# Earlier attention-score matmuls and row maxima in the steady-state turns, and the last batch's normalisation divided between ScalarE and VectorE

A Trainium2 kernel in raw Bass, reviewed for correctness before it was run.

## The reference

~~~python
import numpy as np
import jax
import jax.numpy as jnp
def _softmax(x, axis=-1):
    return jax.nn.softmax(x, axis=axis)
def _gelu(x):
    return jax.nn.gelu(x, approximate=True)
def _silu(x):
    return jax.nn.silu(x)
def _sigmoid(x):
    return jax.nn.sigmoid(x)
def _layernorm(x, axis=-1, eps=1e-05):
    m = jnp.mean(x, axis=axis, keepdims=True)
    v = jnp.var(x, axis=axis, keepdims=True)
    return (x - m) / jnp.sqrt(v + eps)
def _scatter_add(tgt, idx, src, axis=0):
    return tgt.at[idx].add(src)
def _segment_sum(src, seg, n):
    return jax.ops.segment_sum(src, seg, n)
kernel_name = 'mk_recurrent_d1_jaxref_r8_d90832'
def setup_inputs(seed: int=0):
    np.random.seed(seed)
    _w = jnp.asarray
    def _L0_attn_setup():
        import jax, jax.numpy as jnp
        import numpy as np
        HID = 128
        RATIO = 4
        SELECT_K = 64
        WINDOW = 32
        N_HEADS = 16
        SCALE = 1.0 / np.sqrt(HID // N_HEADS)
        def _adjust(t, L):
            cur = t.shape[1]
            if cur < L:
                return jnp.pad(t, ((0, 0), (0, L - cur), (0, 0)))
            return t[:, :L]
        def _attend(x, Wq, bq, Wk, bk, Wv, bv):
            q = x @ Wq + bq
            k = x @ Wk + bk
            v = x @ Wv + bv
            s = jnp.einsum('...qd,...kd->...qk', q, k) * SCALE
            p = jax.nn.softmax(s, axis=-1)
            return jnp.einsum('...qk,...kd->...qd', p, v)
        key = jax.random.key(seed)
        ks = jax.random.split(key, 12)
        std = 0.02
        d = {'hidden_states': jax.random.normal(ks[0], (4, 512, HID), jnp.float32), 'Wq': jax.random.normal(ks[1], (HID, HID), jnp.float32) * std, 'bq': jnp.zeros((HID,), jnp.float32), 'Wk': jax.random.normal(ks[2], (HID, HID), jnp.float32) * std, 'bk': jnp.zeros((HID,), jnp.float32), 'Wv': jax.random.normal(ks[3], (HID, HID), jnp.float32) * std, 'bv': jnp.zeros((HID,), jnp.float32), 'Wo': jax.random.normal(ks[4], (3 * HID, HID), jnp.float32) * std, 'bo': jnp.zeros((HID,), jnp.float32), 'Wg': jax.random.normal(ks[5], (HID, 3), jnp.float32) * std, 'bg': jnp.zeros((3,), jnp.float32), 'Wc': jax.random.normal(ks[6], (RATIO * HID, HID), jnp.float32) * std, 'bc': jnp.zeros((HID,), jnp.float32), 'Ws': jax.random.normal(ks[7], (HID, 1), jnp.float32) * std, 'bs': jnp.zeros((1,), jnp.float32)}
        return d
    _L0_attn_in = _L0_attn_setup()
    def _L0_ffn_setup():
        import jax, jax.numpy as jnp
        import numpy as np
        HEADS = 8
        DIM = 128
        DIM_KEY = 64
        NUM_KEYS = 32
        TOPK = 16
        key = jax.random.key(seed)
        k1, k2, k3, k4, k5 = jax.random.split(key, 5)
        b, n = (4, 256)
        x = jax.random.normal(k1, (b, n, DIM), dtype=jnp.float32)
        Wq = jax.random.normal(k2, (2 * HEADS * DIM_KEY, DIM), dtype=jnp.float32) * 0.02
        keys = jax.random.normal(k3, (HEADS, NUM_KEYS, 2, DIM_KEY), dtype=jnp.float32)
        W_down = jax.random.normal(k4, (8192, DIM), dtype=jnp.float32)
        W_up = jax.random.normal(k5, (8192, DIM), dtype=jnp.float32)
        return {'x': x, 'Wq': Wq, 'keys': keys, 'W_down': W_down, 'W_up': W_up}
    _L0_ffn_in = _L0_ffn_setup()
    _d = {'L0_attn_hidden_states': _L0_attn_in['hidden_states'], 'L0_attn_Wq': _L0_attn_in['Wq'], 'L0_attn_bq': _L0_attn_in['bq'], 'L0_attn_Wk': _L0_attn_in['Wk'], 'L0_attn_bk': _L0_attn_in['bk'], 'L0_attn_Wv': _L0_attn_in['Wv'], 'L0_attn_bv': _L0_attn_in['bv'], 'L0_attn_Wo': _L0_attn_in['Wo'], 'L0_attn_bo': _L0_attn_in['bo'], 'L0_attn_Wg': _L0_attn_in['Wg'], 'L0_attn_bg': _L0_attn_in['bg'], 'L0_attn_Wc': _L0_attn_in['Wc'], 'L0_attn_bc': _L0_attn_in['bc'], 'L0_attn_Ws': _L0_attn_in['Ws'], 'L0_attn_bs': _L0_attn_in['bs'], 'L0_ffn_Wq': _L0_ffn_in['Wq'], 'L0_ffn_keys': _L0_ffn_in['keys'], 'L0_ffn_W_down': _L0_ffn_in['W_down'], 'L0_ffn_W_up': _L0_ffn_in['W_up']}
    _x0 = _d['L0_attn_hidden_states']
    _d['L0_attn_hidden_states'] = jax.random.normal(jax.random.fold_in(jax.random.key(seed), 1), (8, 512, 128), dtype=_x0.dtype)
    del _x0
    return _d
def reference(L0_attn_hidden_states, L0_attn_Wq, L0_attn_bq, L0_attn_Wk, L0_attn_bk, L0_attn_Wv, L0_attn_bv, L0_attn_Wo, L0_attn_bo, L0_attn_Wg, L0_attn_bg, L0_attn_Wc, L0_attn_bc, L0_attn_Ws, L0_attn_bs, L0_ffn_Wq, L0_ffn_keys, L0_ffn_W_down, L0_ffn_W_up):
    def _L0_attn_ref(hidden_states, Wq, bq, Wk, bk, Wv, bv, Wo, bo, Wg, bg, Wc, bc, Ws, bs):
        import jax, jax.numpy as jnp
        import numpy as np
        HID = 128
        RATIO = 4
        SELECT_K = 64
        WINDOW = 32
        N_HEADS = 16
        SCALE = 1.0 / np.sqrt(HID // N_HEADS)
        def _adjust(t, L):
            cur = t.shape[1]
            if cur < L:
                return jnp.pad(t, ((0, 0), (0, L - cur), (0, 0)))
            return t[:, :L]
        def _attend(x, Wq, bq, Wk, bk, Wv, bv):
            q = x @ Wq + bq
            k = x @ Wk + bk
            v = x @ Wv + bv
            s = jnp.einsum('...qd,...kd->...qk', q, k) * SCALE
            p = jax.nn.softmax(s, axis=-1)
            return jnp.einsum('...qk,...kd->...qd', p, v)
        B, L, H = hidden_states.shape
        gates = jax.nn.sigmoid(hidden_states @ Wg + bg)
        gates = gates / (gates.sum(-1, keepdims=True) + 1e-06)
        pad_c = -L % RATIO
        xc = jnp.pad(hidden_states, ((0, 0), (0, pad_c), (0, 0)))
        blocks = xc.reshape(B, -1, RATIO * H)
        compressed = blocks @ Wc + bc
        comp_out = _adjust(_attend(compressed, Wq, bq, Wk, bk, Wv, bv), L)
        k_eff = min(SELECT_K, L)
        scores = (hidden_states @ Ws + bs)[..., 0]
        _, idx = jax.lax.top_k(scores, k_eff)
        idx = jnp.sort(idx, axis=-1)
        selected = jnp.take_along_axis(hidden_states, idx[..., None], axis=1)
        sel_out = _adjust(_attend(selected, Wq, bq, Wk, bk, Wv, bv), L)
        W = min(WINDOW, L)
        pad_w = -L % W
        xw = jnp.pad(hidden_states, ((0, 0), (0, pad_w), (0, 0)))
        Lp = xw.shape[1]
        starts = np.arange(0, Lp - W + 1, W // 2)
        widx = starts[:, None] + np.arange(W)
        win = xw[:, widx]
        win_ctx = _attend(win, Wq, bq, Wk, bk, Wv, bv)
        win_out = _adjust(win_ctx.reshape(B, -1, H), L)
        combined = jnp.concatenate([comp_out * gates[..., 0:1], sel_out * gates[..., 1:2], win_out * gates[..., 2:3]], axis=-1)
        out = combined @ Wo + bo
        out = out * 0.5 + hidden_states * 0.5
        mu = out.mean(-1, keepdims=True)
        var = out.var(-1, keepdims=True)
        return (out - mu) * jax.lax.rsqrt(var + 1e-06)
    def _L0_ffn_ref(x, Wq, keys, W_down, W_up):
        import jax, jax.numpy as jnp
        import numpy as np
        HEADS = 8
        DIM = 128
        DIM_KEY = 64
        NUM_KEYS = 32
        TOPK = 16
        b, n, d = x.shape
        q = (x @ Wq.T).reshape(b, n, 2, HEADS, DIM_KEY).transpose(2, 0, 1, 3, 4)
        sim = jnp.einsum('pbnhd,hkpd->pbnhk', q, keys)
        sx, ix = jax.lax.top_k(sim[0], TOPK)
        sy, iy = jax.lax.top_k(sim[1], TOPK)
        all_scores = (sx[..., :, None] + sy[..., None, :]).reshape(b, n, HEADS, TOPK * TOPK)
        scores, pk_indices = jax.lax.top_k(all_scores, TOPK)
        wd = W_down[pk_indices]
        wu = W_up[pk_indices]
        h = jnp.einsum('bnd,bnhkd->bnhk', x, wd)
        h = jax.nn.gelu(h, approximate=False)
        h = h * jax.nn.softmax(scores, axis=-1)
        return jnp.einsum('bnhk,bnhkd->bnd', h, wu)
    x = L0_attn_hidden_states
    xn = _layernorm(x, axis=-1)
    s = _L0_attn_ref(xn, L0_attn_Wq, L0_attn_bq, L0_attn_Wk, L0_attn_bk, L0_attn_Wv, L0_attn_bv, L0_attn_Wo, L0_attn_bo, L0_attn_Wg, L0_attn_bg, L0_attn_Wc, L0_attn_bc, L0_attn_Ws, L0_attn_bs)
    g = _silu(_L0_ffn_ref(xn, L0_ffn_Wq, L0_ffn_keys, L0_ffn_W_down, L0_ffn_W_up))
    x = x + s * g
    return x
_drawn_inputs = setup_inputs
def setup_inputs(seed=0):
    import zlib
    import numpy as np
    out = dict(_drawn_inputs(seed))
    spreads = {'L0_attn_bq': (0.0, 0.8),
     'L0_attn_bk': (0.0, 0.8),
     'L0_attn_bv': (0.0, 0.8),
     'L0_attn_bo': (0.0, 0.1),
     'L0_attn_bg': (0.0, 0.8),
     'L0_attn_bc': (0.0, 0.8)}
    factors = {'L0_attn_Wq': 8.0,
     'L0_attn_Wk': 8.0,
     'L0_attn_Wv': 8.0,
     'L0_attn_Wo': 6.203,
     'L0_attn_Wg': 8.0,
     'L0_attn_Wc': 8.0,
     'L0_attn_Ws': 8.0}
    for name, (base, spread) in spreads.items():
        noise = np.random.default_rng([zlib.crc32(name.encode()), seed]).standard_normal(out[name].shape)
        drawn = base * np.exp(spread * noise) if base else spread * noise
        out[name] = jnp.asarray(drawn.astype(out[name].dtype))
    for name, factor in factors.items():
        out[name] = (out[name] * factor).astype(out[name].dtype)
    return out
~~~

## The kernel before

This version passed the check below.

Parts that the change does not touch are left out, as marked.

~~~python
from contextlib import ExitStack
import concourse.bass as bass
from concourse import mybir
from concourse.alu_op_type import AluOpType as ALU
F32 = mybir.dt.float32
BF16 = mybir.dt.bfloat16
ACT = mybir.ActivationFunctionType
AX_X = mybir.AxisListType.X
P = 128
RATIO = 4
SELECT_K = 64
WINDOW = 32
STEP_W = WINDOW // 2
N_HEADS = 16
COMP, SEL, WIN = range(3)
HEADS = 8
KEYS = 32
DKEY = 64
TOPK = 16
VECS = 2 * HEADS
SLOTS = 22
PAIRS = [(5, 0), (6, 0), (7, 0), (0, 7), (0, 6), (0, 5), (0, 4), (0, 3), (0, 2), (0, 1), (2, 0),
# ... lines 23 to 26 left out
CANDS = len(PAIRS)
THIRDS = CANDS - 1 - 2 * SLOTS
TWO = 2 * CANDS
# ... lines 30 to 49 left out
OUT_SCALE = 2 * 1e5
OWN = 64.0
TAKEN = -1e30
NO_SCORE = -3.3e38
STRUCK = -1e38
SPILL = 1e37
HALF_V = VECS // 2
HALF_H = HEADS // 2
TIES = VECS
def program(nc, x, wq, bq, wk, bk, wv, bv, wo, bo, wg, bg, wc, bc, ws, bs,
            ffn_wq, ffn_keys, ffn_down, ffn_up, out):
    B, L, D = x.shape
    assert D == P and L % P == 0 and B % 2 == 0
    TB = L // P
    TILES = B * TB
    BLOCKS = L // RATIO
    WPT = P // WINDOW
    WKEYS = STEP_W * (WPT - 1) + WINDOW
    WTOK = STEP_W * WPT * (TB - 1) + WKEYS
    CS = BLOCKS + SELECT_K
    LAST = 2
    SCALE = float((D // N_HEADS) ** -0.5)
    HK = HEADS * KEYS
    assert TB == 4 and BLOCKS == P and TB * WKEYS + CS <= 512 and 2 * HK <= 512
    ctx = ExitStack()
    with ctx:
        def sb(name, shape, dt=F32):
            return ctx.enter_context(nc.sbuf_tensor(name, shape, dt))
        def bank(name):
            return ctx.enter_context(nc.psum_tensor(name, [P, 512], F32))
        def sem(name):
            return ctx.enter_context(nc.semaphore(name))
# ... lines 82 to 91 left out
        last_c, last_f = sim_bank
        last_out = [out_bank, t_bank]
        ident = sb("ident", [P, P])
        ones_row = sb("ones_row", [1, TB * P])
# ... lines 96 to 172 left out
        spare = sb("spare", [P, TB, D])
        sq2, var2, rstd2, nmr2 = (sb(n, [P, TB]) for n in ("sq2", "var2", "rstd2", "nmr2"))
        s_norm = [sb(f"s_norm{i}", [P, TB, D]) for i in range(2)]
        top = [sb(f"top{i}", [P, VECS, TOPK]) for i in range(3)]
        above = sb("above", [P, VECS, KEYS], BF16)
# ... lines 178 to 199 left out
        st2 = sb("st2", [P, TB, 6])
        mv2 = sb("mv2", [P, TB, 2])
        c_sb = sb("c_sb", [TWO, L])
        actT = sb("actT", [TWO, L])
# ... lines 204 to 212 left out
        FWQ_DMAS, ZW_DMAS, DOWN_DMAS, LATE_DMAS = 2, 2 + 4, 2, 9 + 1 + 1
# ... lines 214 to 240 left out
        last_past, last_square, last_kept, last_wgt, blocks_scaled = (
            sem(n) for n in ("last_past", "last_square", "last_kept", "last_wgt", "blocks_scaled"))
        late_act, last_act, last_norm, last_step, last_done = (
            sem(n) for n in ("late_act", "last_act", "last_norm", "last_step", "last_done"))
        last_moments = [sem("last_moments0"), sem("last_moments1")]
        act_done, f_ready, tanh_done, f_out = sem("act_done"), sem("f_ready"), sem("tanh_done"), sem("f_out")
        sel_step, rankT_ready, rankT_out, pick_done = (
# ... lines 248 to 257 left out
        X_PARTS = [(0, 1), (1, 2), (2, 4), (4, B)]
        NORM_GROUPS = [(0, 1), (1, 2), (2, 4), (4, 6), (6, B)]
        POOL_NORMS = [1, 2, 4, 6]
        ACT_NORMS = [3, 5, 7]
        assert sorted([0] + POOL_NORMS + ACT_NORMS) == list(range(B))
        M_UNITS = 11
# ... lines 264 to 273 left out
        CONSTS, PLACES = 5 + WPT, 4
# ... lines 275 to 325 left out
        def _(pool):
# ... lines 327 to 400 left out
            def past_of(n):
# ... lines 402 to 404 left out
                nc.gpsimd.tensor_tensor(past[:, :, :], gap[n % 4][:, :, :],
                                        last8[n % 2][:, :, 7:8].to_broadcast([P, HEADS, CANDS]),
                                        ALU.subtract).then_inc(past_done, 1)
            def count_matrix():
                pool.wait_ge(ahead_done, 1)
# ... lines 410 to 474 left out
            def norm2(b):
                pool.wait_ge(squares2, b + 1)
                nc.gpsimd.tensor_scalar(var2[:, :], sq2[:, :], 1.0 / D, 4e-6, ALU.mult, ALU.add).then_inc(norm2_step, 1)
                pool.wait_ge(norm2_step, b + 1)
                nc.gpsimd.tensor_tensor(rstd2[:, :], var2[:, :], neg_half[:, 0:TB], ALU.pow).then_inc(norm2_ready, 1)
            def gate_silu(b):
                pool.wait_ge(f_out, b + 1)
# ... lines 482 to 484 left out
            def gate_attention(b):
                pool.wait_ge(y_step, 2 * b + 1)
                pool.wait_ge(s_done, b + 1)
                if b >= 1:
                    pool.wait_ge(y_done, b)
                nc.gpsimd.tensor_tensor(y3[:, :, :], y1[:, :, :], s_norm[b % 2][:, :, :],
                                        ALU.mult).then_inc(y_step, 1)
            def add_input(b):
# ... lines 493 to 496 left out
            def turn(n):
# ... lines 498 to 522 left out
                elif n < TILES - 1:
# ... lines 524 to 530 left out
                    if b >= 2:
                        add_input(b - 2)
                else:
                    past_of(n - 2)
                    weigh(n - 4)
# ... lines 536 to 571 left out
            def last_variances(k):
                t = slice(LAST * k, LAST * k + LAST)
                pool.wait_ge(last_moments[k], 2)
                nc.gpsimd.tensor_scalar(var2[:, t], mv2[:, t, 1], 1.0, 4e-6, ALU.mult, ALU.add).then_inc(last_moments[k], 1)
                pool.wait_ge(last_moments[k], 3)
                nc.gpsimd.tensor_tensor(rstd2[:, t], var2[:, t], neg_half[:, t], ALU.pow).then_inc(last_moments[k], 1)
            late_product()
            pool.wait_ge(s_done, B - 1)
# ... lines 580 to 583 left out
        def _(act):
# ... lines 585 to 642 left out
            for b in range(B):
                act.wait_ge(xt_full, b + 1)
                if b == 0:
                    nc.scalar.activation(xT_all[:, 0:P], scratch[0][:, 0:P], ACT.Copy).then_inc(xt_first, 1)
                    nc.scalar.activation(xT_all[:, P:L], scratch[0][:, P:L], ACT.Copy).then_inc(xt_out, 1)
                else:
                    nc.scalar.activation(xT_all[:, bass.ts(b, L)], scratch[b % 2][:, :], ACT.Copy).then_inc(xt_out, 1)
                if b == 0:
# ... lines 651 to 698 left out
            def unit(b, k, outs):
                act.wait_ge(unit_full, m_unit(b, k) + 1)
                for dst, cols, bias, scale in outs:
                    src = scratch[m_unit(b, k) % 2][0:dst.shape[0], cols:cols + dst.shape[1]]
                    if bias is None:
                        last = nc.scalar.activation(dst, src, ACT.Copy)
                    else:
                        last = nc.scalar.activation(dst, src, ACT.Identity, bias=bias[:, 0:1], scale=scale)
                last.then_inc(unit_out, 1)
# ... lines 708 to 713 left out
            def norm_attention(b):
# ... lines 715 to 717 left out
                for j in range(TB):
                    last = nc.scalar.activation(s_norm[b % 2][:, j, :], out_bank[:, bass.ts(j, D)], ACT.Copy,
                                                scale=rstd2[:, j:j + 1])
                last.then_inc(s_done, 1)
            def weights_out(b):
# ... lines 723 to 759 left out
            def last_tanh(k):
# ... lines 761 to 763 left out
                t = slice(LAST * k, LAST * k + LAST)
                f_v = (last_f if k else f_bank)[:, :].rearrange("p (t d) -> p t d", t=TB)[:, t, :]
                nc.scalar.activation(tanh_f[:, t, :], f_v, ACT.Tanh, scale=0.5).then_inc(f_out, 1)
            def last_norms(k):
                act.wait_ge(last_moments[k], 5)
                for j in range(LAST * k, LAST * k + LAST):
                    half = nc.scalar.activation(s_norm[(B - 1) % 2][:, j, :], last_out[k][:, bass.ts(j, D)], ACT.Identity,
                                                bias=nmr2[:, j:j + 1], scale=rstd2[:, j:j + 1])
                half.then_inc(last_norm, 1)
            def window_exps(b, tiles=range(TB)):
                act.wait_ge(max_done, b + 1)
# ... lines 775 to 796 left out
            def pick_matrix(b):
                if b == 0:
                    act.wait_ge(rankT_out, 1)
                    act.wait_ge(consts, CONSTS)
                else:
                    act.wait_ge(pick_done, b)
                for t in range(TB):
# ... lines 804 to 807 left out
            def turn(n):
# ... lines 809 to 834 left out
                elif j == 2:
# ... lines 836 to 842 left out
                    if b < B - 1:
                        unit(b, U_VW, [(vw[:, :], 0, bv_sb, 1.0)])
                    else:
                        unit(b, U_COMP, [(csT[:, 0:BLOCKS], 0, bc_sb, 1.0)])
                elif n < TILES - 1:
# ... lines 848 to 855 left out
                    unit(b, U_QK, [(qcs[:, :], 0, bqs_sb, SCALE), (kcs[:, :], CS, bk_sb, 1.0)])
                else:
                    take_topT(n - 1)
                    out_by_of(n - 3)
# ... lines 860 to 867 left out
            take_queries(0)
            take_topT(2)
            take_sides(0)
            unit(0, U_KW, [(kw[:, :], 0, bk_sb, 1.0)])
            take_gaps(2)
            take_masks()
            out_by_of(0)
            unit(0, U_VW, [(vw[:, :], 0, bv_sb, 1.0)])
            take_rank()
            pick_matrix(0)
            take_sides(1)
            unit(0, U_COMP, [(csT[:, 0:BLOCKS], 0, bc_sb, 1.0)])
            unit(0, U_SEL, [(csT[:, BLOCKS:CS], 0, None, 1.0)])
            exps(0)
            unit(0, U_QK, [(qcs[:, :], 0, bqs_sb, SCALE), (kcs[:, :], CS, bk_sb, 1.0)])
            for n in range(TB, TILES):
                turn(n)
            out_by_of(TILES - 3)
            unit(B - 1, U_VW, [(vw[:, :], 0, bv_sb, 1.0)])
            unit(B - 1, U_V, [(vcs[:, :], 0, bv_sb, 1.0)])
            window_exps(B - 1, range(LAST))
            take_sides(TILES - 2)
            window_exps(B - 1, range(LAST, TB))
            block_exps(B - 1)
            take_sides(TILES - 1)
            last_squares()
            take_window_values(B - 1)
            take_block_values(B - 1)
            exps(TILES - 3)
            take_window_probs(B - 1)
            take_block_probs(B - 1)
            last_exps(TILES - 2)
            last_exps(TILES - 1)
            late_tanh()
            last_tanh(0)
            last_norms(0)
            last_tanh(1)
            last_norms(1)
        @block.vector
        def _(dve):
            def stats_of(src, st, mv, counter, before, done):
                for j in range(TB):
                    last = nc.vector.bn_stats(st[:, j, :], src(j))
                last.then_inc(counter, 1)
                dve.wait_ge(counter, before + 1)
                for j in range(TB):
                    last = nc.vector.bn_aggr(mv[:, j, :], st[:, j, :])
                last.then_inc(done, 1)
            def row_stats(b):
                t = TB * b
                stats_of(lambda j: x_sb[:, t + j, :], st1[:, t:t + TB, :], mv1[:, t:t + TB, :], stats1, b, mean1)
            dve.wait_ge(consts, 2)
            for at, length, i, j, di, dj in pair_runs():
                last = nc.vector.tensor_tensor(rank_sum[:, :, at:at + length],
                                               bass.AP(ident, i, [[P, P], [2 * TOPK, HALF_H], [di, length]]),
                                               bass.AP(ident, TOPK + j, [[P, P], [2 * TOPK, HALF_H], [dj, length]]),
                                               ALU.add)
            last.then_inc(gaps_step, 1)
            nc.vector.tensor_tensor(rank_first[:, :], bass.AP(ident, 0, [[P, P], [2 * TOPK, HALF_H]]),
                                    bass.AP(ident, TOPK, [[P, P], [2 * TOPK, HALF_H]]), ALU.add).then_inc(gaps_step, 1)
            dve.wait_ge(x_in[0], 16)
            row_stats(0)
            dve.wait_ge(consts, 3)
            dve.wait_ge(keysT_ready, 1)
            for half in range(2):
                c = slice(half * DKEY, (half + 1) * DKEY)
                last = nc.vector.tensor_copy(keysT[c, :, half, :], f_bank[c, 0:HK].rearrange("p (h k) -> p h k", k=KEYS))
            last.then_inc(keysT_out, 1)
            dve.wait_ge(x_in[1], 16)
            row_stats(1)
            dve.wait_ge(norm1_ready, 1)
            for t in range(TB):
# ... lines 940 to 943 left out
            nc.vector.tensor_tensor(gaps_of[:, :, :], rank_first[:, :].unsqueeze(2).to_broadcast([P, HALF_H, CANDS]),
                                    rank_sum[:, :, :], ALU.subtract).then_inc(gaps_of_done, 1)
            dve.wait_ge(x_in[2], 16)
            row_stats(2)
# ... lines 948 to 993 left out
            def spill_above(n):
                dve.wait_ge(summed_above, n + 1)
                nc.vector.scalar_tensor_tensor(tie_slots(n),
                                               sim_bank[n % 2][:, 0:TIES].unsqueeze(2).to_broadcast([P, VECS, 8]), 2.0,
                                               rank_row[:, 7:15].unsqueeze(1).to_broadcast([P, VECS, 8]),
                                               ALU.mult, ALU.subtract).then_inc(spill_done, 1)
            def put_ties(n):
                dve.wait_ge(spill_done, n + 1)
# ... lines 1002 to 1030 left out
            def select_tokens(n):
# ... lines 1032 to 1038 left out
                for r in range(SELECT_K // 8):
# ... lines 1040 to 1052 left out
                    dve.wait_ge(sel_step, k)
                    src, dst = dst, (sel_b if dst is sel_a else sel_a)
                k += 1
                chain(k, nc.vector.tensor_scalar(sel_mask[:, :], src[:, :], NO_SCORE, None, ALU.is_equal))
# ... lines 1057 to 1062 left out
            def inverse_row_sums(b):
                dve.wait_ge(p_exp, b + 1)
                nc.vector.reciprocal(rinv[:, :], rsum[:, :]).then_inc(rinv_done, 1)
            def maxima(b):
                dve.wait_ge(s_ready, b + 1)
                nc.vector.tensor_reduce(nmax[:, 0:TB], s_bank[:, 0:TB * WKEYS].rearrange("p (g k) -> p g k", g=TB),
# ... lines 1069 to 1094 left out
                spill_above(1)
                put_ties(1)
                mark_above(2)
                next_8(1, 0)
                gaps_of_thirds(0)
                last_gaps(0)
                next_8(1, 1)
                strike_above(2)
                sum_above(2)
                spill_above(2)
                put_ties(2)
                next_8(2, 0)
                next_8(2, 1)
                select_tokens(3)
                mark_above(3)
                invert_gates()
                strike_above(3)
                first_8(4)
                sum_above(3)
                spill_above(3)
                put_ties(3)
                mark_above(4)
                gaps_of_pairs(2)
                next_8(3, 0)
                gaps_of_thirds(2)
                last_gaps(2)
                next_8(3, 1)
                invert_gate_sums()
            def turn(n):
                b, j = divmod(n, TB)
                strike_above(n)
                if n + 1 in tiles:
                    first_8(n + 1, [0])
                sum_above(n)
                invert_sums(n - 4)
                spill_above(n)
                if j == 0:
                    maxima(b - 1)
                if n + 1 in tiles:
                    first_8(n + 1, [1])
                put_ties(n)
                if n + 1 in tiles:
                    mark_above(n + 1)
                next_8(n, 0)
                if n == TILES - 1:
                    next_8(n, 1)
                gaps_of_pairs(n - 1)
                if j == 0:
                    inverse_row_sums(b - 1)
                if n < TILES - 1:
                    next_8(n, 1)
                gaps_of_thirds(n - 1)
                last_gaps(n - 1)
            first_turns()
            for n in range(TB, TILES):
                turn(n)
            n, b = TILES - 1, B - 1
            def late_gelu():
                dve.wait_ge(c_ready, TILES - TB)
                dve.wait_ge(f_ready, B - 2)
                nc.vector.tensor_tensor(actT[:, :], geluT[:, bass.ts(B - 2, L)], c_bank[0:TWO, :],
                                        ALU.mult).then_inc(late_act, 1)
            def last_past_of(m):
                dve.wait_ge(last8_done, m + 1)
                dve.wait_ge(sideT_ready, m)
                nc.vector.tensor_tensor(past[:, :, :],
                                        t_bank[:, 0:HEADS * CANDS].rearrange("p (h c) -> p h c", c=CANDS),
                                        last8[m % 2][:, :, 7:8].to_broadcast([P, HEADS, CANDS]),
                                        ALU.subtract).then_inc(last_past, 1)
            def last_gelu(k):
                tiles = slice(LAST * k * P, (LAST * k + LAST) * P)
                bank = c_bank if k else last_c
                dve.wait_ge(c_ready, TILES - TB + LAST * (k + 1))
                if k == 0:
                    dve.wait_ge(f_ready, B - 1)
                nc.vector.tensor_tensor(actT[:, tiles], geluT[:, bass.ds(b * L + LAST * k * P, LAST * P)],
                                        bank[0:TWO, tiles], ALU.mult).then_inc(last_act, 1)
            def last_stats(k):
                tiles = range(LAST * k, LAST * k + LAST)
                if k == 0:
                    dve.wait_ge(half_out, 1)
                else:
                    dve.wait_ge(out_ready, B)
                for j in tiles:
                    last = nc.vector.bn_stats(st2[:, j, :], last_out[k][:, bass.ts(j, D)])
                last.then_inc(last_moments[k], 1)
                dve.wait_ge(last_moments[k], 1)
                for j in tiles:
                    last = nc.vector.bn_aggr(mv2[:, j, :], st2[:, j, :])
                last.then_inc(last_moments[k], 1)
            def last_means(k):
                t = slice(LAST * k, LAST * k + LAST)
                dve.wait_ge(last_moments[k], 4)
                nc.vector.scalar_tensor_tensor(nmr2[:, t], mv2[:, t, 0], -1.0, rstd2[:, t],
                                               ALU.mult, ALU.mult).then_inc(last_moments[k], 1)
            def last_weigh(m):
                dve.wait_ge(rden_done, m + 1)
                nc.vector.tensor_tensor(last_wgts[m % 2][:, :, :], last_prob[m % 2][:, :, :],
                                        last_rden[m % 2][:, :].unsqueeze(2).to_broadcast([P, HEADS, CANDS]),
                                        ALU.mult).then_inc(last_wgt, 1)
            def late_half():
                dve.wait_ge(f_ready, B - 1)
                dve.wait_ge(s_done, B - 1)
                dve.wait_ge(y_step, 2 * (B - 2))
                nc.vector.scalar_tensor_tensor(y1[:, :, :], last_f[:, :].rearrange("p (t d) -> p t d", t=TB), 0.5,
                                               s_norm[(B - 2) % 2][:, :, :], ALU.mult, ALU.mult).then_inc(y_step, 1)
            def keep_last(m):
                k = m - (TILES - LAST)
                dve.wait_ge(count_ready, m + 1)
                nc.vector.scalar_tensor_tensor(last_drop[k][:, :, :].rearrange("p h c -> p (h c)"),
                                               (t_bank if k else f_bank)[:, 0:HEADS * CANDS], OUT_SCALE,
                                               gap[m % 4][:, :, :].rearrange("p h c -> p (h c)"),
                                               ALU.mult, ALU.max).then_inc(last_kept, 1)
            def scale_blocks():
                dve.wait_ge(rinv_done, B)
                nc.vector.tensor_tensor(rgate[:, 0:TB], rinv[:, 0:TB],
                                        gates[:, WIN, :, bass.ds(b, 1)].rearrange("p t a -> p (t a)"), ALU.mult)
                nc.vector.tensor_tensor(rgate[:, TB:TB + 2], rinv[:, TB:TB + 2],
                                        gates[:, COMP:SEL + 1, 0, bass.ds(b, 1)].rearrange("p g a -> p (g a)"),
                                        ALU.mult).then_inc(rgate_done, 1)
                dve.wait_ge(rgate_done, B)
                nc.vector.tensor_scalar(p_cs[:, 0:BLOCKS], p_cs[:, 0:BLOCKS], rgate[:, TB:TB + 1], None, ALU.mult)
                nc.vector.tensor_scalar(p_cs[0:SELECT_K, BLOCKS:CS], p_cs[0:SELECT_K, BLOCKS:CS],
                                        rgate[0:SELECT_K, TB + 1:TB + 2], None, ALU.mult).then_inc(blocks_scaled, 1)
            def last_half(k):
                t = slice(LAST * k, LAST * k + LAST)
                dve.wait_ge(f_ready, B + k)
                dve.wait_ge(last_norm, k + 1)
                f_v = (last_f if k else f_bank)[:, :].rearrange("p (t d) -> p t d", t=TB)[:, t, :]
                nc.vector.scalar_tensor_tensor(half_f[:, t, :], f_v, 0.5, s_norm[b % 2][:, t, :],
                                               ALU.mult, ALU.mult).then_inc(last_step, 1)
            def last_finish(k):
                t = slice(LAST * k, LAST * k + LAST)
                dve.wait_ge(last_step, 2 * k + 1)
                dve.wait_ge(f_out, B + k)
                nc.vector.scalar_tensor_tensor(last_y[:, t, :], tanh_f[:, t, :], 1.0, half_f[:, t, :],
                                               ALU.add, ALU.mult).then_inc(last_step, 1)
                dve.wait_ge(last_step, 2 * k + 2)
                nc.vector.tensor_tensor(last_y[:, t, :], last_y[:, t, :],
                                        x_sb[:, TB * b + LAST * k:TB * b + LAST * (k + 1), :],
                                        ALU.add).then_inc(last_done, 1)
            late_gelu()
            maxima(b)
            gaps_of_pairs(n)
            gaps_of_thirds(n)
            last_gaps(n)
            last_past_of(n)
            invert_sums(n - 3)
            late_half()
            inverse_row_sums(b)
            scale_blocks()
            keep_last(n - 1)
            keep_last(n)
            invert_sums(n - 2)
            invert_sums(n - 1)
            invert_sums(n)
            last_weigh(n)
            last_stats(0)
            last_gelu(0)
            last_stats(1)
            last_gelu(1)
            last_means(0)
            last_means(1)
            last_half(0)
            last_finish(0)
            last_half(1)
            last_finish(1)
        @block.tensor
        def _(pe):
            mm = nc.tensor.matmul
            def keep_clock(count):
                for _ in range(count):
                    mm(t_bank[:, HEADS * CANDS:512], ident[:, :], ident[:, 0:512 - HEADS * CANDS], start=True, stop=True)
            def transpose_keys():
                pe.wait_ge(keys_in, 16)
                for t in range(2):
                    last = nc.tensor.transpose(f_bank[:, bass.ts(t, P)], keys_sb[:, t, :], ident[:, :])
                last.then_inc(keysT_ready, 1)
            def fold_weights():
                pe.wait_ge(fwq_in, 16 * FWQ_DMAS)
                pe.wait_ge(keysT_out, 1)
                for h in range(HEADS):
                    last = mm(sim_bank[1][:, bass.ts(h, 2 * KEYS)], fwq_sb[:, h, :],
                              keysT[:, h, :, :].rearrange("p s k -> p (s k)"), start=True, stop=True)
                last.then_inc(fold_ready, 1)
            def fill(u, after=None):
                if u >= 2:
                    pe.wait_ge(unit_out, u - 1)
                if after is not None:
                    pe.wait_ge(unit_out, after + 1)
                return scratch[u % 2]
            def transpose_rows(b):
                pe.wait_ge(xn_done[b % 2], b // 2 + 1)
                if b >= 2:
                    pe.wait_ge(xt_out, b - 1)
                for j in range(TB):
                    last = nc.tensor.transpose(scratch[b % 2][:, bass.ts(j, P)], xn_all[:, TB * b + j, :], ident[:, :])
# ... lines 1292 to 1301 left out
            def scores(n):
                if n == 0:
                    pe.wait_ge(xt_first, 1)
                else:
                    pe.wait_ge(xt_out, n // TB + 1)
                if n >= 2:
# ... lines 1308 to 1325 left out
            def transpose_sides(n):
                if n < TILES - 1:
                    pe.wait_ge(past_done, n + 1)
                else:
                    pe.wait_ge(last_past, 1)
                dst = f_bank if n < TILES - 1 else t_bank
                if n == TILES - 1:
                    pe.wait_ge(slot_gap_done, 2 * TILES)
# ... lines 1334 to 1339 left out
            def count_places(n):
                pe.wait_ge(sideT_out, n + 1)
                if n < TILES - 1:
                    pe.wait_ge(square_done, n + 1)
                else:
                    pe.wait_ge(last_square, 1)
                dst, one, two = (f_bank, sideT, squareT) if n < TILES - 1 else (t_bank, last_sideT, last_squareT)
                for k in range(HEADS // 2):
                    o = dst[:, bass.ts(k, TWO)]
# ... lines 1349 to 1351 left out
            def expert_weights(n):
                dst = last_c if TILES - TB <= n < TILES - LAST else c_bank
                if n == TILES - TB:
                    pe.wait_ge(sim_used, TILES - 1)
# ... lines 1356 to 1363 left out
                elif n < TILES - 1:
                    pe.wait_ge(wgt_done, n + 1)
                    w, heads = (wgt if n < TILES - LAST else last_wgts)[n % 2], HEADS
                else:
                    pe.wait_ge(last_wgt, 1)
                    w, heads = last_wgts[n % 2], HEADS
# ... lines 1370 to 1406 left out
            def project_values(b):
                o = fill(m_unit(b, U_V))
                mm(o[:, 0:CS], wv_sb[:, :], csT[:, :], start=True, stop=True).then_inc(unit_full, 1)
            def window_scores(b):
                pe.wait_ge(unit_out, m_unit(b, U_KW) + 1)
                if b == 0:
                    pe.wait_ge(gate_exp, 1)
                else:
                    pe.wait_ge(s_done, b)
                mm(s_bank[:, 0:TB * WKEYS], ident16[:, :], win_mask[:, :, :].rearrange("p g k -> p (g k)"),
                   start=True, stop=False)
                for g in range(TB):
                    k0 = g * WPT * STEP_W
                    mm(s_bank[:, bass.ts(g, WKEYS)], qw[:, bass.ts(g, P)], kw[:, k0:k0 + WKEYS],
                       start=False, stop=(g == TB - 1))
            def block_scores(b):
                pe.wait_ge(unit_out, m_unit(b, U_QK) + 1)
                c0 = TB * WKEYS
# ... lines 1425 to 1450 left out
                                    ident[0:SELECT_K, 0:SELECT_K]).then_inc(unit_full, 1)
            def add_rows(k):
                j = LAST * k
                if k == 0:
                    pe.wait_ge(p_exp, B)
                else:
                    pe.wait_ge(last_kept, 2)
                mm(last_out[k][:, bass.ds(j * D, LAST * D)], ident[:, :],
                   xn_all[:, bass.ds(TILES - TB + j, LAST), :].rearrange("p t d -> p (t d)"), start=True, stop=False)
            def attention_out(b, tiles=range(TB)):
                if 0 in tiles:
                    pe.wait_ge(unit_out, m_unit(b, U_PTC) + 1)
                    if b >= 1:
                        pe.wait_ge(f_out, min(b, B - 2))
                    else:
                        pe.wait_ge(bo_put, 16 * TB)
                for j in tiles:
                    if b < B - 1:
                        o = out_bank[:, bass.ts(j, D)]
                        mm(o, xT_all[:, bass.ts(b * TB + j, P)], off_mean[:, :], start=True, stop=False)
                    else:
                        o = last_out[j // LAST][:, bass.ts(j, D)]
                    if j == 0:
                        mm(o, pT_cs[:, 0, :], vwc[:, 0, :], start=False, stop=False)
                        mm(o, pT_cs[0:SELECT_K, 1, :], vwc[0:SELECT_K, 1, :], start=False, stop=False)
                    last = mm(o, pT_win[:, j, :], vww[:, j, :], start=False,
                              stop=(b < B - 1 or j % LAST == LAST - 1))
                if TB - 1 in tiles:
                    last.then_inc(out_ready, 1)
                elif b == B - 1:
                    last.then_inc(half_out, 1)
            def turn(n):
                b, j = divmod(n, TB)
                if j == 0:
                    project_values(b - 1)
                    top_columns(n - 1)
                    if b >= 2:
                        window_scores(b - 1)
                    block_scores(b - 1)
                    transpose_sides(n - 2)
                    pair_gaps(n - 1)
                    values_out(b - 1)
                    expert_weights(n - 4)
                    block_values_out(b - 1)
                    if n + 2 in tiles:
                        scores(n + 2)
                    count_places(n - 2)
                elif j == 1:
                    top_columns(n - 1)
                    if b >= 2:
                        experts_out(b - 2)
                    transpose_window_probs(b - 1)
                    pair_gaps(n - 1)
                    transpose_block_probs(b - 1)
                    transpose_sides(n - 2)
                    project_window(b, U_QW, wq_sb)
                    project_window(b, U_KW, wk_sb)
                    expert_weights(n - 4)
                    if n + 2 in tiles:
                        scores(n + 2)
                    count_places(n - 2)
                elif j == 2:
                    attention_out(b - 1, range(2))
                    top_columns(n - 1)
                    attention_out(b - 1, range(2, TB))
                    transpose_sides(n - 2)
                    pair_gaps(n - 1)
                    if b < B - 1:
                        project_window(b, U_VW, wv_sb)
                    else:
                        project_blocks(b, range(RATIO))
                    if n + 2 in tiles:
                        scores(n + 2)
                    expert_weights(n - 4)
                    count_places(n - 2)
                elif n < TILES - 1:
                    top_columns(n - 1)
                    project_selected(b)
                    pair_gaps(n - 1)
                    transpose_sides(n - 2)
                    project_blocks(b, range(RATIO))
                    scores(n + 2)
                    project_pairs(b)
                    count_places(n - 2)
                    expert_weights(n - 4)
                else:
                    top_columns(n - 1)
                    project_selected(b)
                    pair_gaps(n - 1)
                    transpose_sides(n - 2)
                    project_pairs(b)
                    expert_weights(n - 4)
                    top_columns(n)
                    window_scores(b)
                    pair_gaps(n)
                    block_scores(b)
                    count_places(n - 2)
            def transpose_masks():
                pe.wait_ge(sel_step, 2 * (SELECT_K // 8) + 1)
                for t in range(TB):
                    last = mm(c_bank[:, bass.ts(t, B)], sel_mask[:, bass.ts(t, P)], ident16[0:B, 0:B],
                              start=True, stop=True)
                last.then_inc(maskT_ready, 1)
            def count_ranks():
                pe.wait_ge(maskT_out, 1)
                pe.wait_ge(up_to_step, 3)
                mm(c_bank[:, TILES:2 * TILES], up_to16[:, :], maskT[:, :], start=True, stop=False)
                for back in range(1, TB):
                    last = mm(c_bank[:, TILES + back * B:2 * TILES], ones16[:, :], maskT[:, 0:TILES - back * B],
                              start=False, stop=(back == TB - 1))
                last.then_inc(rankT_ready, 1)
            def expert_parts():
                pe.wait_ge(down_in, 16 * DOWN_DMAS)
                pe.wait_ge(expert_of_done, 1)
                pe.wait_ge(places, PLACES)
                for k in range(2):
                    mm(c_bank[:, 0:TWO], down_sb[:, k, :], expert_of[:, k, :], start=(k == 0), stop=(k == 1))
                for k in range(2):
# ... lines 1569 to 1640 left out
            count_places(1)
            window_scores(0)
            for n in range(TB, TILES):
                turn(n)
# ... lines 1645 to 1670 left out
_INS = ["L0_attn_hidden_states", "L0_attn_Wq", "L0_attn_bq", "L0_attn_Wk", "L0_attn_bk", "L0_attn_Wv",
        "L0_attn_bv", "L0_attn_Wo", "L0_attn_bo", "L0_attn_Wg", "L0_attn_bg", "L0_attn_Wc", "L0_attn_bc",
        "L0_attn_Ws", "L0_attn_bs", "L0_ffn_Wq", "L0_ffn_keys", "L0_ffn_W_down", "L0_ffn_W_up"]
def kernel(**inputs):
# ... lines 1675 to 1679 left out
    for name in _INS:
        a = np.ascontiguousarray(inputs[name])
        arrays[f"in_{name}"] = a
        args.append(nc.dram_tensor(f"in_{name}", a.shape, mybir.dt.from_np(a.dtype), kind="ExternalInput").ap())
    shape = inputs["L0_attn_hidden_states"].shape
    args.append(nc.dram_tensor("out_0", shape, F32, kind="ExternalOutput").ap())
# ... lines 1686 to 1689 left out
~~~

## The change

The change shortens two waits. In the steady turns, `window_scores(b)` moves into the preceding fourth turn and `block_scores(b - 1)` opens the next one, so VectorE can take `maxima(b - 1)` sooner. In the tail, ScalarE normalises the first half of the last batch before its tanh work. VectorE normalises the second half itself from `mv2` and `rstd2` with one fused subtract-and-multiply per tile, so `last_means(1)` and `last_norms(1)` are no longer needed.

~~~diff
--- before.py
+++ after.py
@@ -898,12 +898,11 @@
             take_block_probs(B - 1)
             last_exps(TILES - 2)
             last_exps(TILES - 1)
             late_tanh()
+            last_norms(0)
             last_tanh(0)
-            last_norms(0)
             last_tanh(1)
-            last_norms(1)
         @block.vector
         def _(dve):
             def stats_of(src, st, mv, counter, before, done):
                 for j in range(TB):
@@ -1125,12 +1124,12 @@
                 strike_above(n)
                 if n + 1 in tiles:
                     first_8(n + 1, [0])
                 sum_above(n)
+                if j == 0:
+                    maxima(b - 1)
                 invert_sums(n - 4)
                 spill_above(n)
-                if j == 0:
-                    maxima(b - 1)
                 if n + 1 in tiles:
                     first_8(n + 1, [1])
                 put_ties(n)
                 if n + 1 in tiles:
@@ -1186,8 +1185,14 @@
                 t = slice(LAST * k, LAST * k + LAST)
                 dve.wait_ge(last_moments[k], 4)
                 nc.vector.scalar_tensor_tensor(nmr2[:, t], mv2[:, t, 0], -1.0, rstd2[:, t],
                                                ALU.mult, ALU.mult).then_inc(last_moments[k], 1)
+            def norm_half(k):
+                dve.wait_ge(last_moments[k], 4)
+                for j in range(LAST * k, LAST * k + LAST):
+                    last = nc.vector.tensor_scalar(s_norm[b % 2][:, j, :], last_out[k][:, bass.ts(j, D)],
+                                                   mv2[:, j, 0:1], rstd2[:, j:j + 1], ALU.subtract, ALU.mult)
+                last.then_inc(last_moments[k], 1)
             def last_weigh(m):
                 dve.wait_ge(rden_done, m + 1)
                 nc.vector.tensor_tensor(last_wgts[m % 2][:, :, :], last_prob[m % 2][:, :, :],
                                         last_rden[m % 2][:, :].unsqueeze(2).to_broadcast([P, HEADS, CANDS]),
@@ -1218,9 +1223,12 @@
                                         rgate[0:SELECT_K, TB + 1:TB + 2], None, ALU.mult).then_inc(blocks_scaled, 1)
             def last_half(k):
                 t = slice(LAST * k, LAST * k + LAST)
                 dve.wait_ge(f_ready, B + k)
-                dve.wait_ge(last_norm, k + 1)
+                if k == 0:
+                    dve.wait_ge(last_norm, 1)
+                else:
+                    dve.wait_ge(last_moments[k], 5)
                 f_v = (last_f if k else f_bank)[:, :].rearrange("p (t d) -> p t d", t=TB)[:, t, :]
                 nc.vector.scalar_tensor_tensor(half_f[:, t, :], f_v, 0.5, s_norm[b % 2][:, t, :],
                                                ALU.mult, ALU.mult).then_inc(last_step, 1)
             def last_finish(k):
@@ -1253,9 +1261,9 @@
             last_gelu(0)
             last_stats(1)
             last_gelu(1)
             last_means(0)
-            last_means(1)
+            norm_half(1)
             last_half(0)
             last_finish(0)
             last_half(1)
             last_finish(1)
@@ -1481,13 +1489,11 @@
                     last.then_inc(half_out, 1)
             def turn(n):
                 b, j = divmod(n, TB)
                 if j == 0:
+                    block_scores(b - 1)
                     project_values(b - 1)
                     top_columns(n - 1)
-                    if b >= 2:
-                        window_scores(b - 1)
-                    block_scores(b - 1)
                     transpose_sides(n - 2)
                     pair_gaps(n - 1)
                     values_out(b - 1)
                     expert_weights(n - 4)
@@ -1530,8 +1536,10 @@
                     transpose_sides(n - 2)
                     project_blocks(b, range(RATIO))
                     scores(n + 2)
                     project_pairs(b)
+                    if b >= 1:
+                        window_scores(b)
                     count_places(n - 2)
                     expert_weights(n - 4)
                 else:
                     top_columns(n - 1)
~~~

## The check

The check is the build for the chip, then a run in the instruction-level simulator with its race detector on. The run must end, and the outputs must be finite and agree with the reference within bounds. The ways it can end:

A. it passes
B. a data race: two accesses to the same memory (SBUF, PSUM or DRAM) that nothing orders, a PSUM bank conflict among them
C. a semaphore race: a wait that different increments can meet, or an increment or clear that is not ordered with a wait and can change what the wait sees
D. deadlock or hang: instructions wait on each other for ever, whether the build finds the cycle, the simulator stops, or the run times out
E. NaN or inf turns up in an output or on the way
F. wrong values: finite, but they differ from the reference by more than the check allows
G. a read of memory that was never written or still holds another tile's data, or an access out of bounds
H. the build refuses the kernel: no space, an operand or instruction that the hardware rules do not allow, or a check of the builder such as low-precision accumulation
I. the chip stops the program with an error

## The review, before the run

**Window scores, PE.** The set of calls is unchanged. Batch 0 runs before the loop, batches 1..B-2 now run at turn 4b+3, and B-1 runs in the final branch. `add_rows(0)` waits for `p_exp` before writing `out_bank`, which suggests that `s_bank` and `out_bank` share a bank. Either way, `pe.wait_ge(s_done, b)` puts the new write after `norm_attention(b-1)`, and so after that batch's exps and attention reads. `qw` and `kw` are covered by the `U_KW` wait, and their next overwrite comes later in PE order.

**Deadlock at that wait.** PE now waits for `norm_attention(b-1)` before `count_places(n-2)` and `expert_weights(n-4)`. ScalarE must reach that norm without needing either one. `out_by_of(n-3)` uses the count from the previous turn. The unchanged final branch already waits for the norm ahead of `count_places(n-2)`. The exact ScalarE placement is hidden, so some risk remains.

**Maxima, VectorE.** `maxima(b-1)` now precedes `invert_sums(n-4)` and `spill_above(n)`. Its `s_ready` comes from the first PE work of turn n, which appears to need only VectorE work of turn n-1. `scores(n+1)` needs the similarity bank of tile n-1, and `expert_weights(n-5)` needs `invert_sums(n-5)`. No cycle found. `block_scores` is not a numbered scratch unit, so unit numbering is unaffected.

**Semaphore counts.** `last_moments[1]` goes 1, 2 (VectorE), 3, 4 (Pool), then 5 from `norm_half(1)`, and `last_half(1)` waits for 5. `last_moments[0]` still reaches 5 through `last_means(0)`. `last_norm` now stops at 1, and the only visible wait asks for 1. `f_out` still reaches B and B+1.

**`s_norm[(B-1)%2]`.** ScalarE writes tiles 0–1 and VectorE writes tiles 2–3, so the regions are disjoint. The old Pool reader is ordered by `late_half`'s `y_step` wait of 2(B-2). The VectorE write and read of tiles 2–3 are separated by the wait for 5.

**Numerics and operands.** `(x - mean) * rstd` equals the former scale-and-bias form. The operands are two fp32 `[P,1]` scalars and one PSUM input. `t_bank` columns 256:512 match `add_rows(1)`, and `out_ready` orders the read.

**Least trusted: the PSUM reads of f in the tail.** `last_tanh(k)` on ScalarE and `last_half(k)` on VectorE read the same slice of the same bank: `f_bank` columns 0:256 for k=0, `last_f` columns 256:512 for k=1.

Before the change, ScalarE ran `last_tanh(0)`, `last_norms(0)`, `last_tanh(1)`, `last_norms(1)`. VectorE's `dve.wait_ge(last_norm, k + 1)` therefore also put each `last_half(k)` after `last_tanh(k)`.

That hidden ordering is now gone:
- k=0: `last_norms(0)` runs before `last_tanh(0)`, so `last_norm >= 1` says nothing about the tanh. Once `f_ready >= B`, both engines may read `f_bank`.
- k=1: `last_moments[1] >= 5` comes from VectorE itself, and `f_ready >= B + 1` releases both readers. The earlier `f_out >= B` wait in `last_finish(0)` covers only `last_tanh(0)`.

The `f_out` wait for the same k stands in `last_finish(k)`, after the PSUM read, so it is too late. The Trainium skill's PSUM page says ScalarE and VectorE on one bank and quadrant collide even when both only read, and that the reads may return wrong data. A checker that counts this as a bank conflict rejects the tail. One that ignores read against read would accept it. Moving a wait for `f_out >= B + k` ahead of `last_half(k)` would close the gap.

The older `late_half` and `late_tanh` pair stays ordered, provided `last_exps` waits for `last_kept`: `late_half` precedes `keep_last`, and `late_tanh` follows `last_exps`.

Chances: A 0.38, B 0.47, C 0.02, D 0.08, E 0.01, F 0.02, G 0.01, H 0.01, I 0.00.

Forecast: B

## The result

The version failed with a data race.

~~~text
PsumBankConflict: PSUM bank conflict (core 0): DVE READ(f_bank) and the earlier Activation READ(f_bank) both use PSUM bank 6, partitions 0-31, and nothing orders them: the earlier instruction is Activation instruction #709 and engine DVE is only synchronized with Activation instructions through #708. Two engines may not access one 2048-byte PSUM bank within the same 32-partition quadrant at the same time, reads included and whether or not their bytes overlap (here partitions 0-127 on Activation and 0-127 on DVE): the bank is one single-ported RAM per partition and the hardware does not arbitrate. On trn2 the NEFF runs to completion and NRT reports TRAINIUM_NC_ERROR_TYPE_PSUM_COLLISION (NRT_EXEC_COMPLETED_WITH_ERR, code 1004), a colliding read can return corrupted data and a colliding Activation or DVE write is mostly dropped; measured for every pairing of a PE write, an Activation read or write and a DVE read or write in one block, clean across quadrants and across banks. Order the two with a semaphore wait, or put them on different banks. (neuron-cc's scheduler fences such pairs, in a pass concourse does not run; Tile serializes the accesses to each PSUM bank.)
Prior Instruction I-2049 : ACT Activation wait:S[f_out]>=7 out=[dt.float32@tanh_f_set:[[512, 128], [1, 256]]] in=[dt.float32@f_bank_set:[[512, 128], [1, 256]], 0, 0.5, 0] func=ActivationFunctionType.Tanh  update:S[f_out]++1
Current Instruction I-4457 : DVE TensorScalarPtr wait:S[last_norm]>=1 out=[dt.float32@half_f_set:[[512, 128], [1, 256]]] in=[dt.float32@f_bank_set:[[512, 128], [1, 256]], 0.5, dt.float32@s_norm1_set:[[512, 128], [1, 256]]] op0=AluOpType.mult reverse0=False op1=AluOpType.mult reverse1=False apply_transpose=False is_tensor_scalar_addr=False is_scalar_tensor_tensor=True is_tensor_tensor_scan=False negate_second_output=False  update:S[last_step]++1
~~~

## The repair

A later version passed the same check. Against the failing version:

~~~diff
--- before.py
+++ after.py
@@ -1217,19 +1217,19 @@
                 nc.vector.tensor_tensor(rgate[:, TB:TB + 2], rinv[:, TB:TB + 2],
                                         gates[:, COMP:SEL + 1, 0, bass.ds(b, 1)].rearrange("p g a -> p (g a)"),
                                         ALU.mult).then_inc(rgate_done, 1)
                 dve.wait_ge(rgate_done, B)
                 nc.vector.tensor_scalar(p_cs[:, 0:BLOCKS], p_cs[:, 0:BLOCKS], rgate[:, TB:TB + 1], None, ALU.mult)
                 nc.vector.tensor_scalar(p_cs[0:SELECT_K, BLOCKS:CS], p_cs[0:SELECT_K, BLOCKS:CS],
                                         rgate[0:SELECT_K, TB + 1:TB + 2], None, ALU.mult).then_inc(blocks_scaled, 1)
             def last_half(k):
                 t = slice(LAST * k, LAST * k + LAST)
-                dve.wait_ge(f_ready, B + k)
+                dve.wait_ge(f_out, B + k)
                 if k == 0:
                     dve.wait_ge(last_norm, 1)
                 else:
                     dve.wait_ge(last_moments[k], 5)
                 f_v = (last_f if k else f_bank)[:, :].rearrange("p (t d) -> p t d", t=TB)[:, t, :]
                 nc.vector.scalar_tensor_tensor(half_f[:, t, :], f_v, 0.5, s_norm[b % 2][:, t, :],
                                                ALU.mult, ALU.mult).then_inc(last_step, 1)
             def last_finish(k):
                 t = slice(LAST * k, LAST * k + LAST)
~~~

## Why

**The fault.** In the tail, ScalarE and VectorE both read the same half of the bank that holds the FFN result. `last_tanh(k)` reads `f_v`, and `last_half(k)` reads a `f_v` built by the same expression. For k = 0 this is columns 0 to 255 of `f_bank`. The message shows the same `[[512, 128], [1, 256]]` pattern on both instructions.

Before the change, ScalarE ran `last_tanh(0)`, `last_norms(0)`, `last_tanh(1)`, `last_norms(1)`. VectorE's `dve.wait_ge(last_norm, k + 1)` protected `s_norm`. It also placed each `last_half(k)` after `last_tanh(k)`, because the norm that raised `last_norm` came later in ScalarE's program.

The change removed that second ordering with these lines:

- ScalarE now runs `last_norms(0)` ahead of `last_tanh(0)`, so `last_norm` is 1 before the tanh has run.
- `last_half(0)` keeps `dve.wait_ge(last_norm, 1)`, which now covers only the norm.
- `last_half(1)` waits for `last_moments[1]` to reach 5, and `norm_half(1)` on VectorE itself raises it to 5.

**The message in order.** The failing VectorE instruction carries `wait:S[last_norm]>=1`. The ScalarE instruction is a Tanh with `wait:S[f_out]>=7` and `update:S[f_out]++1`. With B = 8 it takes `f_out` from 7 to 8, so it is `last_tanh(0)`.

The tool counts it as Activation instruction #709 and reports that DVE is "only synchronized with Activation instructions through #708". This fits code order: the last activation of `last_norms(0)` stands directly before `last_tanh(0)`. The wait `dve.wait_ge(f_out, B + k)` did exist, but in `last_finish(k)`, after the PSUM read.

**The repair.** One line changes: `last_half(k)` waits for `f_out` at B + k in place of `f_ready` at B + k. `last_tanh(0)` raises `f_out` to 8 = B and `last_tanh(1)` raises it to 9 = B + 1. Each VectorE read therefore starts only after the ScalarE read of the same half has completed.

This is a cure, because it adds a real semaphore order between the two reads. The price is that the half product can no longer run beside its tanh. The dropped `f_ready` wait is covered through the tanh, which reads the same PE result. The repaired version passed with the race detector on, so PE's write is still ordered before VectorE's read.

The same line also covers k = 1. From the printed code that pair was unordered too: the last `f_out` wait printed before it is the one for B in `last_finish(0)`, and that covers `last_tanh(0)` alone. The run stopped at k = 0, so it gave no report for k = 1.

**What needed no undoing.** The moves of `window_scores`, `block_scores` and `maxima`, the new `norm_half(1)`, and the order of `last_norms(0)` before `last_tanh(0)` all remain in the version that passed. The move of the norm exposed the missing wait but needed no undoing.

**Not settled.** The message shows that the two reads were unordered. It does not show how far they overlapped in time, nor whether any value would have changed.

## On a chip

Yes, if the two reads overlap in time: the Trainium skill's PSUM page reports that a ScalarE read beside a VectorE read of one bank and quadrant raised `PSUM_COLLISION` in 20 of 20 executes with overlapping streams, with mostly wrong data for colliding readers and status 1004. That rests on the skill page and the tool message; this kernel on a chip is not run.

## The review in hindsight

The forecast of B was right, and the review named the exact pair. The deciding step was to ask what each wait used to imply: "`last_norms(0)` runs before `last_tanh(0)`, so `last_norm >= 1` says nothing about the tanh." It also saw that the `f_out` wait in `last_finish(k)` comes after the PSUM read, and it proposed the wait that the repair uses.

The remaining flaw is the weight given to A. The 0.38 seems to rest on "One that ignores read against read would accept it." The PSUM page it cited counts reads against reads as collisions, and the check's wording includes "a PSUM bank conflict". That should have moved more weight to B. The review found no cycle in the moved score matmuls and left some risk open because the ScalarE placement was hidden; those lines stayed in the version that passed.

## What to carry to other kernels

A wait on an increment attached to a ScalarE or VectorE compute instruction also orders the compute instructions that stand before it in that engine's program; an increment on a nop, or a DMA that the engine issued earlier, gives no such order by itself. When instructions on that engine are swapped, or the wait is replaced by one on another semaphore, list every access the old wait covered and find a new wait for each. In PSUM, include pairs of reads: the PSUM page counts ScalarE and VectorE reading one bank and quadrant at once as a collision. A wait placed after the read, as in `last_finish`, does not protect it.
